# A change to a kernel

A Trainium2 kernel in raw Bass. Each change is traced through the code before it is run; then its result is given, and at the end why.

## The inputs

From the reference program:

~~~python
kernel_name = 'mk_flamingo_gated_d1_seqx_r8_84c938'
~~~

The reference program's inputs, by name, type and shape:

~~~text
x: float32 [32, 128, 128]
ctx_1024: float32 [32, 128, 128]
g_xattn: float32 [1]
g_ffn: float32 [1]
L0_xattn_W_qkv: float32 [128, 384]
L0_xattn_b_qkv: float32 [384]
L0_xattn_W_out: float32 [128, 128]
L0_xattn_b_out: float32 [128]
L0_ffn_Wg: float32 [128, 8]
L0_ffn_W1: float32 [8, 128, 512]
L0_ffn_b1: float32 [8, 512]
L0_ffn_W2: float32 [8, 512, 128]
L0_ffn_b2: float32 [8, 128]
~~~

## The kernel

This version passes the check below. Parts that the changes do not touch are left out, as marked.

~~~python
import struct
from contextlib import ExitStack
import concourse.bass as bass
from concourse import mybir
F32 = mybir.dt.float32
BF16 = mybir.dt.bfloat16
U32 = mybir.dt.uint32
ALU = mybir.AluOpType
ACT = mybir.ActivationFunctionType
AX = mybir.AxisListType
P = 128
GB = 4
# ... lines 13 to 17 left out
def flamingo_kernel(nc, x, ctx_in, g_xattn, g_ffn, w_qkv, b_qkv, w_out, b_out, wg, w1, b1, w2, b2, consts, out):
    B, L, D = x.shape
    E, _, F = w1.shape
    T = B * L
    CAP = -(-T // E)
    DE = D + E
    HEADS = 16
    HD = D // HEADS
    HV = 32
    SCALE = float(HD) ** -0.5
    NG = B // GB
    GT = GB * L
    SLOTS = len(Q_PARTS)
    HALF = P // 2
    HH = HEADS // 2
    KR = HALF - 2
    FC = F // P
    ET = CAP // P
    NONE = 2 * T
    FIRST, LAST = -8, 4 * (NG - 1) + 11
    assert L == P and D == P and CAP == 4 * P and F == 4 * P and E == 8
    with ExitStack() as ctx:
        def sb(name, shape, dt=F32):
            return ctx.enter_context(nc.sbuf_tensor(name, shape, dt))
        def ps(name, banks=2):
            return ctx.enter_context(nc.psum_tensor(name, [P, banks, 512], F32))
        def sem(name):
            return ctx.enter_context(nc.semaphore(name))
        def sem2(name):
            return [sem(name + "0"), sem(name + "1")]
        rec_dram = nc.dram_tensor("rec_dram", (T, REC), F32).ap()
        S = ps("S")
        TS = ps("TS")
        O = ps("O", 1)
        M = ps("M", 1)
        X = ps("X")
        cst = sb("cst", [P, 2 * P + GB * E + B])
        ident = cst[:, 0:P]
# ... lines 56 to 58 left out
        ones_b = sb("ones_b", [P, P], BF16)
# ... lines 60 to 63 left out
        bq_s = sb("bq_s", [P, 1])
        bv = sb("bv", [P, D])
        wout = sb("wout", [P, D])
        wout_g = sb("wout_g", [P, DE])
# ... lines 68 to 73 stand in the diff
        gains = sb("gains", [P, 2])
        tg = sb("tg", [P, 2])
        pool_c = sb("pool_c", [P, 3, GB])
        zeros = sb("zeros", [P, REC])
# ... lines 78 to 81 left out
        cT = [sb(f"cT{i}", [P, GT]) for i in range(2)]
# ... lines 83 to 93 left out
        qp = [sb(f"qp{i}", [P, HH, GT], BF16) for i in range(3)]
        kp = [sb(f"kp{i}", [P, HH, GT], BF16) for i in range(3)]
        vals = [sb(f"vals{i}", [P, GB, HEADS, HV]) for i in range(2)]
# ... lines 97 to 108 left out
        rec = [sb(f"rec{i}", [P, GB, D + DE]) for i in range(3)]
        lmax = sb("lmax", [P, GB])
        ldif = sb("ldif", [P, GB, E])
        lexp = sb("lexp", [P, GB, E])
        lsum = sb("lsum", [P, GB])
# ... lines 114 to 124 stand in the diff
        w2s = [sb(f"w2s{i}", [P, FC, D]) for i in range(2)]
        b1_all = sb("b1_all", [P, E, FC])
        b2_all = sb("b2_all", [P, E, D])
# ... lines 128 to 131 left out
        xeT = [sb(f"xeT{i}", [P, CAP]) for i in range(2)]
# ... lines 133 to 137 left out
        s_cst, s_wqkv, s_bias, s_late = sem("s_cst"), sem("s_wqkv"), sem("s_bias"), sem("s_late")
        s_zero, s_vset, s_tanh, s_pset, s_gain = sem("s_zero"), sem("s_vset"), sem("s_tanh"), sem("s_pset"), sem("s_gain")
        x_in = [sem(f"x_in{i}") for i in range(NG)]
        c_in, m_in = sem2("c_in"), sem2("m_in")
        q_in, k_in = [sem(f"q_in{i}") for i in range(3)], [sem(f"k_in{i}") for i in range(3)]
        x1_out = [sem(f"x1_out{i}") for i in range(3)]
        sent = [sem(f"sent{i}") for i in range(3)]
        p_cT, p_xT, p_q, p_k, p_v = sem("p_cT"), sem("p_xT"), sem("p_q"), sem("p_k"), sem("p_v")
        g_zero = sem("g_zero")
        g_vals, a_pad, v_pad, g_pad = sem("g_vals"), sem("a_pad"), sem("v_pad"), sem("g_pad")
        p_back, a_O = sem("p_back"), sem("a_O")
        p_S, p_m, p_T, p_O, p_oT, p_at = sem("p_S"), sem("p_m"), sem("p_T"), sem("p_O"), sem("p_oT"), sem("p_at")
        p_xl, p_pos, p_wm, p_wT, p_wl = sem("p_xl"), sem("p_pos"), sem("p_wm"), sem("p_wT"), sem("p_wl")
# ... lines 151 to 162 stand in the diff
        g_fence, a_qf, a_kf = sem("g_fence"), sem("a_qf"), sem("a_kf")
        q_rest, k_rest = sem("q_rest"), sem("k_rest")
        w1_in, w2_in, xe_in, xr_in, fin_out = sem2("w1_in"), sem2("w2_in"), sem2("xe_in"), sem2("xr_in"), sem2("fin_out")
        b12_in, v_b1 = sem("b12_in"), sem("v_b1")
        p_eT, p_H, p_Y = sem("p_eT"), sem("p_H"), sem("p_Y")
        a_eT, a_H, v_H, v_gate2, v_tok, v_res, v_fin = (sem("a_eT"), sem("a_H"), sem("v_H"), sem("v_gate2"), sem("v_tok"),
                                                        sem("v_res"), sem("v_fin"))
# ... lines 170 to 174 left out
        def is_batch(n):
            return 0 <= n < B
        def is_group(g):
            return 0 <= g < NG
        BATCH_TASKS = ("m", "at", "back", "oT")
        def x_tasks(c):
            j, g = c % GB, c // GB
            first = {1: ("v", g), 2: ("cT", g + 2), 3: ("k", g + 2)}.get(j)
            third = {0: ("xl", g), 1: ("pos", g - 2)}.get(j)
            if g + 2 == 0:
                first, third = (first, ("k", 0)) if j == 2 else (None if j == 3 else first, third)
            second = {2: ("xT", g + 2), 3: ("q", g + 2)}.get(j)
# ... lines 187 to 189 left out
            ok = lambda t: t is not None and (is_batch(t[1]) if t[0] in BATCH_TASKS else is_group(t[1]))
            return [[t for t in bank if ok(t)] for bank in (bank0, bank1, bank2)]
        before = {}
        for bank in range(3):
            last = None
            for c in range(FIRST, LAST + 1):
# ... lines 196 to 202 stand in the diff
        oT_out = M[:, 0, 2 * L:3 * L]
        o_out = O[:, 0, 0:2 * L]
        def bank_free(eng, name, idx):
            t = before[(name, idx)]
            if t is not None:
                eng.wait_ge(emptied[t[0]], t[1] + 1)
        def split(eng, ops, side, H):
# ... lines 210 to 214 left out
            ops.tensor_tensor(rest[side][:], full[side][:], first, ALU.subtract)
            ops.tensor_tensor(parts[side][p][:, 1, :], full[side][:], first, ALU.subtract).then_inc((q_rest, k_rest)[side], 1)
            eng.wait_ge((q_rest, k_rest)[side], H + 1)
            ops.tensor_tensor(parts[side][p][:, 2, :], rest[side][:], parts[side][p][:, 1, :],
                              ALU.subtract).then_inc((q_split, k_split)[side], 1)
# ... lines 220 to 225 stand in the diff
        block = ctx.enter_context(nc.Block())
        @block.sync
        def _(sp):
# ... lines 229 to 232 left out
            for i in range(2):
                for a in range(2):
                    at = i * D + a * HALF
                    sp.dma_start(bqk[a * HALF:(a + 1) * HALF, i:i + 1],
                                 b_qkv[at:at + HALF].rearrange("(h d o) -> d h o", d=HD, o=1),
                                 allow_slow_non_contiguous=True).then_inc(s_bias, 16)
            sp.dma_start(gains[:, 0:1], g_xattn.rearrange("(a n) -> a n", a=1).broadcast_to([P, 1])).then_inc(s_gain, 16)
            sp.dma_start(gains[:, 1:2], g_ffn.rearrange("(a n) -> a n", a=1).broadcast_to([P, 1])).then_inc(s_gain, 16)
# ... lines 241 to 244 left out
            def late_loads():
                sp.dma_start(wg_sb[:], wg).then_inc(s_wg, 16)
                sp.dma_start(x_sb[:, GB:2 * GB, 0:D], x_v[:, GB:2 * GB, :]).then_inc(x_in[1], 16)
                sp.dma_start(bv[:], b_qkv[2 * D:3 * D].rearrange("(a n) -> a n", a=1).broadcast_to([P, D])).then_inc(s_late, 16)
                sp.dma_start(bout[:], b_out.rearrange("(a n) -> a n", a=1).broadcast_to([P, D])).then_inc(s_late, 16)
                sp.dma_start(wout[:], w_out).then_inc(s_late, 16)
# ... lines 251 to 274 left out
            def step(c):
                j, g = c % GB, c // GB
                loads, stores = j == 0 and is_group(g + 2), j == 0 and is_group(g - 2)
                if is_batch(c - 1):
# ... lines 279 to 281 left out
                    for i in range(2):
                        sp.wait_ge((a_m, v_m)[i], c)
                        sp.dma_start(qp[G % 3][KR + i:P:HALF, :, t0:t0 + L], mrow[p][:, i, :]).then_inc(m_in[p], 16)
# ... lines 285 to 290 left out
                if stores:
                    sp.wait_ge(v_x1, GB * (g - 2) + GB)
                    sl = bass.ds((g - 2) * GB, GB)
                    sp.dma_start(out_v[:, sl, :], rec[(g - 2) % 3][:, :, D:2 * D]).then_inc(x1_out[(g - 2) % 3], 16)
# ... lines 295 to 303 left out
                if c == B + 2:
# ... lines 305 to 309 left out
                    sp.dma_start(b2_all[:], b2.rearrange("(a e) n -> a (e n)", a=1).broadcast_to([P, E * D])).then_inc(b12_in, 16)
# ... lines 311 to 315 left out
            for p in range(3):
                sp.wait_ge(sent[p], zeros_sent(p) + 16 * GB * len(range(p, NG, 3)))
# ... lines 318 to 333 left out
            for p in range(3):
                sp.wait_ge(x1_out[p], 16 * len(range(p, NG, 3)))
# ... lines 336 to 338 left out
        def _(pe):
            def group_task(name, idx):
                bank_free(pe, name, idx)
                if name == "cT":
                    pe.wait_ge(c_in[idx % 2], 16 * (idx // 2) + 16)
                    if idx == 0:
                        pe.wait_ge(s_cst, 16)
                    for k in range(GB):
                        mm = nc.tensor.transpose(X[:, 1, k * L:(k + 1) * L], c_sb[idx % 2][:, k, :], ident)
                    mm.then_inc(p_cT, 1)
                elif name == "xT":
                    pe.wait_ge(a_xn, idx + 1)
                    for k in range(GB):
                        mm = nc.tensor.transpose(X[:, 0, k * L:(k + 1) * L], xn[:, k, :], ident)
                    mm.then_inc(p_xT, 1)
                elif name == "k":
                    pe.wait_ge(a_cT, idx + 1)
                    if idx == 0:
                        pe.wait_ge(s_vset, 1)
                    nc.tensor.matmul(X[:, 1, :], wk_dh[:], cT[idx % 2][:], start=True, stop=True).then_inc(p_k, 1)
                elif name == "q":
                    pe.wait_ge(a_xT, idx + 1)
                    nc.tensor.matmul(X[:, 0, :], wq_dh[:], xnT[idx % 2][:], start=True, stop=True).then_inc(p_q, 1)
                elif name == "v":
                    for k in range(GB):
                        mm = nc.tensor.matmul(X[:, 1, k * L:(k + 1) * L], cT[idx % 2][:, k * L:(k + 1) * L],
                                              wqkv[:, 2 * D:3 * D], start=True, stop=True)
                    mm.then_inc(p_v, 1)
                elif name == "xl":
                    if idx == 0:
                        pe.wait_ge(v_wgc, 1)
                    for k in range(GB):
                        mm = nc.tensor.matmul(X[:, 1, k * E:(k + 1) * E], xnT[idx % 2][:, k * L:(k + 1) * L], wg_c[:],
                                              start=True, stop=True)
# ... lines 373 to 384 stand in the diff
                if u == 0 and n % GB == 0:
                    pe.wait_ge(q_in[b], 16 * SLOTS * (n // GB // 3 + 1))
                    pe.wait_ge(k_in[b], 16 * SLOTS * (n // GB // 3 + 1))
                for a in range(2):
                    rows = slice(a * HALF, a * HALF + KR)
                    if 2 * n + u >= 1:
                        pe.wait_ge(v_red, 2 * (2 * n + u) - 1 + a)
                    for i in range(4):
                        h = 4 * u + i
                        mm = nc.tensor.matmul(S[:, a, i * L:(i + 1) * L], qp[b][rows, h, t0:t0 + L], kp[b][rows, h, t0:t0 + L],
                                              start=True, stop=True)
                    mm.then_inc(p_S, 1)
            def shifted(n, u):
# ... lines 398 to 400 left out
                for a in range(2):
                    rows = slice(a * HALF, (a + 1) * HALF)
                    if 2 * n + u >= 1:
                        pe.wait_ge(a_exp, 2 * (2 * n + u) - 1 + a)
                    for i in range(4):
                        h = 4 * u + i
                        mm = nc.tensor.matmul(TS[:, a, i * L:(i + 1) * L], kp[b][rows, h, t0:t0 + L], qp[b][rows, h, t0:t0 + L],
                                              start=True, stop=True)
                    mm.then_inc(p_T, 1)
            def values(n, u, a):
                G, k = n // GB, n % GB
# ... lines 412 to 418 stand in the diff
                        pe.wait_ge(v_wl, 1)
                for i in range(4):
                    h = 8 * a + 4 * u + i
                    mm = nc.tensor.matmul(o_out[i * HV:(i + 1) * HV, u * L:(u + 1) * L], vals[G % 2][:, k, h, :],
                                          prob[n % 2][:, h * L:(h + 1) * L], start=(a == 0), stop=(a == 1))
                if u == 1 and a == 1:
                    mm.then_inc(p_O, 1)
            def step(c):
# ... lines 427 to 429 left out
                at_q = {0: [t for t in groups if t[0] in ("v", "cT") or t[0] == "k" and j == 3], 1: [],
                        2: [t for t in groups if t[0] in ("xT", "q", "xl") or t[0] == "k" and j == 2],
                        3: [t for t in groups if t[0] == "pos"]}
                if is_batch(c):
                    scores(c, 0)
                if is_batch(c - 2):
                    shifted(c - 2, 0)
                if is_batch(c - 1):
                    bank_free(pe, "m", c - 1)
                    pe.wait_ge(v_red, 4 * c)
                    nc.tensor.transpose(m_out, negm[(c - 1) % 2][:], ident).then_inc(p_m, 1)
                for t in at_q[0]:
                    group_task(t[0], t[1])
                if is_batch(c - 5):
                    bank_free(pe, "at", c - 5)
                    pe.wait_ge(a_oT, c - 4)
# ... lines 446 to 459 stand in the diff
                    shifted(c - 2, 1)
                for t in at_q[2]:
# ... lines 462 to 482 stand in the diff
                    pe.wait_ge(v_wT, 1)
                    nc.tensor.matmul(O[:, 0, 0:E], outT[:, 0, :], wg_c[:], start=True, stop=True)
                    nc.tensor.matmul(O[:, 0, E:2 * E], outT[:, 1, :], wg_c[:], start=True, stop=True).then_inc(p_wl, 1)
            run_steps(step)
            def turn(e):
# ... lines 488 to 490 left out
                for t in range(ET):
                    mm = nc.tensor.transpose(S[:, e % 2, t * P:(t + 1) * P], xe[e % 2][:, t, 0:D], ident)
                mm.then_inc(p_eT, 1)
            def hidden(e):
                pe.wait_ge(a_eT, e + 1)
                pe.wait_ge(w1_in[e % 2], 16 * (e // 2) + 16)
                for f in range(FC):
                    if e >= 1:
                        pe.wait_ge(a_H if f % 2 == 0 else v_H, 2 * (e - 1) + f // 2 + 1)
                    bank = (TS[:, 0, :], O[:, 0, :], TS[:, 1, :], M[:, 0, :])[f]
                    nc.tensor.matmul(bank, w1s[e % 2][:, f * P:(f + 1) * P], xeT[e % 2][:], start=True, stop=True).then_inc(p_H, 1)
            def outputs(e):
# ... lines 503 to 505 left out
                for h in range(2):
                    if e >= 1:
                        pe.wait_ge(v_fin, 2 * (e - 1) + h + 1)
                    for i in range(ET // 2):
                        t = h * (ET // 2) + i
                        for f in range(FC):
                            mm = nc.tensor.matmul(X[:, h, i * P:(i + 1) * P], hid[e % 2][:, f, t * P:(t + 1) * P],
                                                  w2s[e % 2][:, f, :], start=(f == 0), stop=(f == FC - 1))
                    mm.then_inc(p_Y, 1)
            pe.wait_ge(w1_in[0], 16)
            pe.wait_ge(v_red, 4 * B)
            for _ in range(6):
                nc.tensor.matmul(S[:, 1, :], ident, w1s[0][:], start=True, stop=True)
# ... lines 519 to 532 left out
        def _(act):
            def proj(side, H):
# ... lines 535 to 537 left out
                bias = bq_s[:, 0:1] if side == 0 else bqk[:, 1:2]
                nc.scalar.activation(full[side][:], X[:, side, :], ACT.Identity, bias=bias,
                                     scale=(SCALE, 1.0)[side]).then_inc((a_qf, a_kf)[side], 1)
            def first_part(side, H):
                act.wait_ge((a_qf, a_kf)[side], H + 1)
                if H >= 2:
                    act.wait_ge((q_in, k_in)[side][(H - 2) % 3], 16 * SLOTS * ((H - 2) // 3 + 1))
                nc.scalar.activation(parts[side][H % 2][:, 0, :], full[side][:], ACT.Copy).then_inc((a_q, a_k)[side], 1)
            def normed1(H, ks):
                if ks[0] == 0:
                    act.wait_ge(g_nm, H + 1)
                    if H >= 1:
                        act.wait_ge(p_xT, H)
                for k in ks:
# ... lines 552 to 557 stand in the diff
                act.wait_ge(p_T, 2 * (2 * n + u) + a + 1)
                first = (2 * a + u) * 4 * L
                nc.scalar.activation(prob[n % 2][:, first:first + 4 * L], TS[:, a, :], ACT.Exp).then_inc(a_exp, 1)
            def step(c):
                j, g = c % GB, c // GB
                if is_batch(c - 4):
                    n = c - 4
                    act.wait_ge(p_O, n + 1)
                    if n >= 2:
                        act.wait_ge(p_back, n - 1)
                    nc.scalar.activation(oraw[n % 2][:], o_out, ACT.Copy).then_inc(a_O, 1)
                if is_batch(c - 2):
                    exps(c - 2, 0, 0)
                if is_batch(c - 1):
# ... lines 572 to 575 left out
                    nc.scalar.activation(mrow[n % 2][:, 0, :], m_out, ACT.Copy).then_inc(a_m, 1)
                if is_batch(c - 2):
                    exps(c - 2, 0, 1)
                if j == (2 if g + 2 else 1) and is_group(g + 2):
                    H = g + 2
                    act.wait_ge(p_cT, H + 1)
                    if H >= 2:
                        act.wait_ge(p_v, H - 1)
                    nc.scalar.activation(cT[H % 2][:], X[:, 1, :], ACT.Copy).then_inc(a_cT, 1)
                if c == -6:
                    act.wait_ge(s_bias, 64)
                if j == (3 if g + 2 else 2) and is_group(g + 2):
# ... lines 588 to 590 left out
                if j == 2 and is_group(g + 2) and g + 2 != 0:
                    normed1(g + 2, (2, 3)).then_inc(a_xn, 1)
                if c == -5:
                    act.wait_ge(s_vset, 2)
# ... lines 595 to 600 stand in the diff
                    exps(c - 2, 1, 0)
                    exps(c - 2, 1, 1)
                if j == 2 and is_group(g + 2):
                    H = g + 2
# ... lines 605 to 607 left out
                    nc.scalar.activation(xnT[H % 2][:], X[:, 0, :], ACT.Copy).then_inc(a_xT, 1)
                if j == 3 and is_group(g + 2):
                    proj(0, g + 2)
                if j == 3 and is_group(g + 2) and g + 2 != 0:
                    first_part(1, g + 2)
                if j == 3 and is_group(g + 2):
                    first_part(0, g + 2)
                if is_batch(c - 4):
# ... lines 616 to 619 left out
                    nc.scalar.activation(onT[n % 2][:], oT_out, ACT.Copy).then_inc(a_oT, 1)
                if j == 1 and g + 2 == 0:
                    normed1(0, (0, 1, 2, 3)).then_inc(a_xn, 1)
                elif c == -3:
                    normed1(1, (0, 1))
                if j == 1 and is_group(g - 2):
                    G = g - 2
                    act.wait_ge(g_ldif, G + 1)
                    nc.scalar.activation(rec[G % 3][:, :, 2 * D + 1], token_code[:, G * GB:(G + 1) * GB], ACT.Copy)
                    nc.scalar.activation(lexp[:], ldif[:], ACT.Exp).then_inc(a_lexp, 1)
            nc.scalar.memzero(qp[0][:]).then_inc(a_pad, 1)
            run_steps(step)
            def expert(e):
                p = e % 2
# ... lines 634 to 636 left out
                nc.scalar.activation(xeT[p][:], S[:, p, :], ACT.Copy).then_inc(a_eT, 1)
                for f in (0, 2):
# ... lines 639 to 641 left out
                    nc.scalar.activation(hid[p][:, f, :], TS[:, f // 2, :], ACT.Relu, bias=b1_act[p][:, 0, f:f + 1]).then_inc(a_H, 1)
                if e < E - 1:
                    load_b1(e + 1)
            def load_b1(e):
                nc.scalar.activation(b1_act[e % 2][:], b1_all[:, bass.ds(e, 1), :], ACT.Copy)
# ... lines 647 to 651 left out
        def _(dve):
            V = nc.vector
            def fence(i):
                return V.tensor_reduce(fence_v[:, i:i + 1], ident[:, 0:4], AX.X, ALU.max)
            def top(n, u):
                if n >= 2 and u == 0:
                    dve.wait_ge(p_m, n - 1)
                for a in range(2):
                    dve.wait_ge(p_S, 2 * (2 * n + u) + a + 1)
                    first = a * HH + 4 * u
                    V.tensor_reduce(negm[n % 2][:, first:first + 4], S[:, a, :].rearrange("p (h k) -> p h k", k=L),
                                    AX.X, ALU.max, negate=True).then_inc(v_red, 1)
# ... lines 664 to 670 stand in the diff
                    dve.wait_ge(v_on, n)
                V.reciprocal(rl[:].rearrange("p (a h) -> p a h", a=2), o[:, :, :, HD]).then_inc(v_rl, 1)
# ... lines 673 to 678 stand in the diff
                                         rl[:, a * HH:(a + 1) * HH].unsqueeze(2).broadcast_to([P, HH, HD]), ALU.mult)
                mm.then_inc(v_on, 1)
            def residual(n):
                dve.wait_ge(p_at, n + 1)
                dve.wait_ge(g_xb, n // GB + 1)
                G, row1 = n // GB, rec[n // GB % 3][:, n % GB, D:D + DE]
                if n % GB == 0 and G >= 3:
                    dve.wait_ge(sent[G % 3], zeros_sent(G % 3) + 16 * GB * (G // 3))
                    dve.wait_ge(x1_out[G % 3], 16 * (G // 3))
# ... lines 688 to 709 stand in the diff
            def x_logits(H):
                dve.wait_ge(p_xl, H + 1)
# ... lines 712 to 730 stand in the diff
                lgs = rec[G % 3][:, :, 2 * D:2 * D + E]
# ... lines 732 to 745 stand in the diff
                V.tensor_tensor(mask[:], iota, choice[:].unsqueeze(2).broadcast_to([P, GB, E]), ALU.is_equal).then_inc(v_mask, 1)
            PLACE = 2
            def positions(G):
                dve.wait_ge(p_pos, G + 1)
                V.tensor_tensor(at_e[:].rearrange("p k e -> p (k e)"), X[:, 1, 0:GB * E],
                                mask[:].rearrange("p k e -> p (k e)"), ALU.mult).then_inc(v_pos, 1)
            def place(G):
                def done(i):
                    dve.wait_ge(v_place, PLACE * G + i)
                dve.wait_ge(v_pos, G + 1)
                dve.wait_ge(a_lexp, G + 1)
# ... lines 757 to 763 stand in the diff
                V.tensor_tensor(slot[G % 3][:], base[:], over[:], ALU.add).then_inc(v_slot, 1)
            def place_last(G):
                def done(i):
                    dve.wait_ge(v_place, PLACE * G + i)
# ... lines 768 to 774 stand in the diff
                dve.wait_ge(a_lexp, G + 1)
                V.tensor_reduce(lsum[:], lexp[:], AX.X, ALU.add).then_inc(v_xn2, 1)
                dve.wait_ge(v_xn2, 1)
                V.reciprocal(rec[G % 3][:, :, 2 * D], lsum[:])
                dve.wait_ge(g_nm2, 1)
                for k in range(GB):
                    V.scalar_tensor_tensor(rec[G % 3][:, k, 0:D], rec[G % 3][:, k, D:2 * D], rs2[:, 1, k:k + 1],
                                           nm2[:, k:k + 1].broadcast_to([P, D]), ALU.mult, ALU.add).then_inc(v_last, 1)
            def ones_in(i):
                V.memset(kp[i][:].rearrange("p h n -> p (h n)").bitcast(F32), ONES_B).then_inc(v_pad, 1)
            def weights():
                dve.wait_ge(s_wqkv, 16)
                V.tensor_copy(wk_dh[:].rearrange("p (a d h) -> p a d h", a=2, d=HD),
                              wqkv[:, D:2 * D].rearrange("p (a h d) -> p a d h", a=2, d=HD))
                V.tensor_copy(wq_dh[:].rearrange("p (a d h) -> p a d h", a=2, d=HD),
                              wqkv[:, 0:D].rearrange("p (a h d) -> p a d h", a=2, d=HD)).then_inc(s_vset, 1)
            def step(c):
                j, g = c % GB, c // GB
                if j == 2 and is_group(g - 2):
                    positions(g - 2)
                if is_batch(c):
# ... lines 796 to 813 stand in the diff
                    x_logits(g)
                if j == 0 and is_group(g - 2):
                    route(g - 2)
                if j == 2 and is_group(g - 2) and g - 2 < NG - 1:
                    place(g - 2)
                if j == 2 and g - 2 == NG - 1:
                    place_last(NG - 1)
                if c == -6:
                    split(dve, V, 1, 0)
                    moments1(1)
# ... lines 824 to 826 left out
                if c == -8:
                    moments1(0)
                if j == 3 and is_group(g + 3) and g + 3 >= 2:
                    moments1(g + 3)
                    gathered1(g + 3)
                if c == -7:
                    dve.wait_ge(s_bias, 64)
                    V.tensor_scalar(bq_s[:], bqk[:, 0:1], SCALE, None, ALU.mult).then_inc(s_vset, 1)
# ... lines 835 to 837 left out
            for c in range(FIRST, LAST + 1):
                if c == -4:
                    ones_in(2)
# ... lines 841 to 847 stand in the diff
                    dve.wait_ge(s_late, 48)
                    dve.wait_ge(s_tanh, 1)
# ... lines 850 to 855 stand in the diff
                if c == 1:
                    dve.wait_ge(p_wl, 1)
                    V.tensor_copy(wout_g[:, D:DE], O[:, 0, 0:E])
                    V.tensor_copy(bout_g[:, D:DE], O[:, 0, E:2 * E]).then_inc(v_wl, 1)
            def relus(e):
                p = e % 2
                for f in (1, 3):
# ... lines 863 to 869 left out
                    V.tensor_scalar(hid[p][:, f, :], (O if f == 1 else M)[:, 0, :], b1_dve[p][:, 0, f:f + 1], 0.0, ALU.add, ALU.max).then_inc(v_H, 1)
            def load_b1(e):
                return V.tensor_copy(b1_dve[e % 2][:], b1_all[:, bass.ds(e, 1), :])
            def residual2(e):
# ... lines 874 to 877 left out
                V.tensor_scalar(gate2[p][:], xr[p][:, :, D], tg[:, 1:2], None, ALU.mult).then_inc(v_gate2, 1)
                V.tensor_scalar(tok[p][:], xr[p][:, :, D + 1], -1.0, float(NONE), ALU.mult, ALU.add).then_inc(v_tok, 1)
                dve.wait_ge(v_gate2, e + 1)
                for t in range(ET):
                    mm = V.scalar_tensor_tensor(fin[p][:, t, :], b2_all[:, e, :], gate2[p][:, t:t + 1],
                                                xr[p][:, t, 0:D], ALU.mult, ALU.add)
                mm.then_inc(v_res, 1)
            def finish(e, h):
# ... lines 886 to 888 left out
                for i in range(ET // 2):
                    t = h * (ET // 2) + i
                    mm = V.scalar_tensor_tensor(fin[p][:, t, :], X[:, h, i * P:(i + 1) * P], gate2[p][:, t:t + 1],
                                                fin[p][:, t, :], ALU.mult, ALU.add)
                mm.then_inc(v_fin, 1)
# ... lines 894 to 906 left out
        def _(pool):
            G_ = nc.gpsimd
            def fence():
                return G_.tensor_tensor(fence_p[:], pool_c[:, 0, 0:1], pool_c[:, 0, 0:1], ALU.add).then_inc(g_fence, 1)
            def root(H, mv, rs, ready, e):
                pool.wait_ge(ready, H + 1)
                G_.tensor_tensor(rs[:, 0, :], mv[:, :, 1], pool_c[:, 0, :], ALU.add).then_inc(e, 1)
                pool.wait_ge(e, H + 1)
                return G_.tensor_tensor(rs[:, 1, :], rs[:, 0, :], pool_c[:, 1, :], ALU.pow)
            def statistics1(H):
                pool.wait_ge(v_mv1, H + 1)
# ... lines 918 to 920 left out
                G_.tensor_tensor(neg1[:], mv1[:, :, 0], pool_c[:, 2, :], ALU.mult).then_inc(g_neg, 1)
                root(H, mv1, rs1, v_mv1, g_e1).then_inc(g_rs1, 1)
                pool.wait_ge(g_neg, H + 1)
                pool.wait_ge(g_rs1, H + 1)
                G_.tensor_tensor(nm1[:], neg1[:], rs1[:, 1, :], ALU.mult).then_inc(g_nm, 1)
                if H >= 2:
# ... lines 927 to 934 stand in the diff
                pool.wait_ge(v_mv2, G + 1)
                G_.tensor_tensor(neg2[:], mv2[:, :, 0], pool_c[:, 2, :], ALU.mult).then_inc(g_neg2, 1)
                root(G, mv2, rs2, v_mv2, g_e2).then_inc(g_rs2, 1)
                pool.wait_ge(g_neg2, 1)
                pool.wait_ge(g_rs2, G + 1)
                G_.tensor_tensor(nm2[:], neg2[:], rs2[:, 1, :], ALU.mult).then_inc(g_nm2, 1)
                scaled(G)
            def norm2(G):
                to, spread = rec[G % 3][:, :, 0:D], [P, GB, D]
                if G >= 1:
                    pool.wait_ge(g_ldif, G)
                root(G, mv2, rs2, v_mv2, g_e2).then_inc(g_rs2, 1)
                scaled(G)
                G_.tensor_tensor(to, rec[G % 3][:, :, D:2 * D], mv2[:, :, 0:1].broadcast_to(spread), ALU.subtract).then_inc(g_sub2, 1)
                pool.wait_ge(g_rs2, G + 1)
                pool.wait_ge(g_sub2, G + 1)
                G_.tensor_tensor(to, to, rs2[:, 1, :].unsqueeze(2).broadcast_to(spread), ALU.mult).then_inc(g_xn2, 1)
            def scatter(G, k):
                p = G % 3
                if k == 0:
# ... lines 955 to 957 left out
                    if G < NG - 1:
                        pool.wait_ge(g_xn2, G + 1)
                    pool.wait_ge(v_slot, G + 1)
                    if G == NG - 1:
                        pool.wait_ge(g_fence, NG - 1)
                    fence()
                if G == NG - 1:
                    pool.wait_ge(v_last, k + 1)
                G_.indirect_dma_start(rec_dram, bass.IndirectOffsetOnAxis(slot[p][:, k:k + 1], 0), rec[p][:, k, 0:REC], None,
                                      bounds_check=T - 1, oob_is_err=False).then_inc(sent[p], 16)
            def step(c):
                j, g = c % GB, c // GB
                if j == 0 and is_group(g + 2) and g + 2 >= 2:
                    statistics1(g + 2)
                if j == 0 and is_group(g - 2):
                    if g - 2 < NG - 1:
# ... lines 974 to 978 left out
                if c == -7:
                    for i in (1, 2):
                        G_.memset(qp[i][:].rearrange("p h n -> p (h n)").bitcast(F32), 0.0).then_inc(g_pad, 1)
                for i in ((c - 1,) if 0 <= c - 1 < ZEROED else ()):
# ... lines 983 to 988 stand in the diff
                    pool.wait_ge(v_xl, H + 1)
                    if H == 0:
                        pool.wait_ge(v_wl, 1)
                    rows = x_sb[:, H * GB:(H + 1) * GB, :]
                    G_.tensor_tensor(rows, rows, bout_g[:].unsqueeze(1).broadcast_to([P, GB, DE]), ALU.add).then_inc(g_xb, 1)
                if j == 3 and is_group(g + 2) and g + 2 != 0:
                    split(pool, G_, 1, g + 2)
                if j < 3 and is_group(g - 3) and g - 3 < NG - 2:
                    pool.wait_ge(v_x1, min(c - 4, B))
                    scatter(g - 3, j + 1)
                if j >= 2 and g - 2 == NG - 2:
                    for k in range(GB // 2):
                        scatter(NG - 2, (j - 2) * (GB // 2) + k)
                elif j == 3 and g - 2 == NG - 1:
                    for k in range(GB):
                        scatter(NG - 1, k)
                elif j == 3 and is_group(g - 2):
                    scatter(g - 2, 0)
            def zero_records(i):
                pool.dma_start(rec_dram[i * (T // ZEROED):(i + 1) * (T // ZEROED), :].rearrange("(p a) c -> p a c", p=P),
                               zeros[:].unsqueeze(1).broadcast_to([P, T // P // ZEROED, REC])).then_inc(sent[i % 3], 16)
            G_.memset(mean_w[:], 1.0 / D).then_inc(g_mean, 1)
            G_.memset(pool_c[:, 0, :], EPS)
            G_.memset(pool_c[:, 2, :], -1.0)
            G_.memset(pool_c[:, 1, :], -0.5).then_inc(s_pset, 1)
            G_.memset(zeros[:], 0.0).then_inc(s_zero, 1)
            pool.wait_ge(s_zero, 1)
            for i in range(2):
                G_.memset(vals[i][:], 0.0).then_inc(g_zero, 1)
            pool.wait_ge(g_zero, 2)
            for i in range(2):
                for a in range(2):
                    one = a * (HV // 2) + HD
                    G_.memset(vals[i][:, :, a * HH:(a + 1) * HH, one:one + 1], 1.0).then_inc(g_vals, 1)
            pool.wait_ge(s_pset, 1)
            run_steps(step)
            def rows_out(e, h):
                p = e % 2
                pool.wait_ge(v_fin, 2 * e + h + 1)
                if h == 0:
                    pool.wait_ge(v_tok, e + 1)
                    pool.wait_ge(g_fence, NG + e)
                    fence()
                for i in range(ET // 2):
                    t = h * (ET // 2) + i
                    G_.indirect_dma_start(out_rows, bass.IndirectOffsetOnAxis(tok[p][:, t:t + 1], 0), fin[p][:, t, :], None,
                                          bounds_check=T - 1, oob_is_err=False).then_inc(fin_out[p], 16)
            for p in range(3):
                pool.wait_ge(x1_out[p], 16 * len(range(p, NG, 3)))
# ... lines 1038 to 1064 left out
~~~

## The check

Each version is built for the chip and then run in the instruction-level simulator with its race detector on. The run must end, and the outputs must be finite and agree with the reference within bounds. A version can fail by a data race, a semaphore race, a deadlock, NaN or inf, wrong values, a read of memory that it has not written, or a refusal by the build. The simulator fills memory that was never written with NaN and refuses most reads of bytes that still belong to an earlier tile.

## Change 1, to the kernel above

~~~diff
--- before.py
+++ after.py
@@ -68,6 +68,7 @@
         bout = sb("bout", [P, D])
         bout_g = sb("bout_g", [P, DE])
         outT = sb("outT", [P, 2, P])
+        bvT = sb("bvT", [P, P])
         wg_sb = sb("wg_sb", [P, E])
         wg_c = sb("wg_c", [P, E])
         mean_w = sb("mean_w", [P, P])
@@ -114,11 +115,11 @@
         cand = sb("cand", [P, GB, E])
         choice = sb("choice", [P, GB])
         mask = sb("mask", [P, GB, E], BF16)
-        seen = sb("seen", [P, E], BF16)
-        seen_g = sb("seen_g", [P, E])
+        seen = sb("seen", [P, GB, E], BF16)
         at_e = sb("at_e", [P, GB, E])
         loc = sb("loc", [P, GB])
         over = sb("over", [P, GB])
+        none_c = sb("none_c", [P, GB])
         base = sb("base", [P, GB])
         slot = [sb(f"slot{i}", [P, GB], U32) for i in range(3)]
         w1s = [sb(f"w1s{i}", [P, F]) for i in range(2)]
@@ -151,12 +152,14 @@
         a_cT, a_xT, a_q, a_k, a_m = sem("a_cT"), sem("a_xT"), sem("a_q"), sem("a_k"), sem("a_m")
         a_exp, a_oT, a_lexp = sem("a_exp"), sem("a_oT"), sem("a_lexp")
         g_neg2, g_nm2, v_xn2, v_last = sem("g_neg2"), sem("g_nm2"), sem("v_xn2"), sem("v_last")
+        p_bvT, v_bvT, p_bvo, v_bvo, a_v = sem("p_bvT"), sem("v_bvT"), sem("p_bvo"), sem("v_bvo"), sem("a_v")
+        v_seen0, g_seen = sem("v_seen0"), sem("g_seen")
         s_wg, g_mean, v_wgc, v_wT, v_wl, v_xl, g_sd, g_sub2, g_neg, g_nm, g_ldif = (sem("s_wg"), sem("g_mean"), sem("v_wgc"), sem("v_wT"), sem("v_wl"),
                                                              sem("v_xl"), sem("g_sd"), sem("g_sub2"), sem("g_neg"), sem("g_nm"), sem("g_ldif"))
-        v_st1, v_mv1, v_v, v_red, v_m = (sem("v_st1"), sem("v_mv1"), sem("v_v"), sem("v_red"), sem("v_m"))
+        v_st1, v_mv1, v_red, v_m = (sem("v_st1"), sem("v_mv1"), sem("v_red"), sem("v_m"))
         a_xn = sem("a_xn")
         v_rl, v_on, v_x1, v_st2, v_mv2, g_xn2 = sem("v_rl"), sem("v_on"), sem("v_x1"), sem("v_st2"), sem("v_mv2"), sem("g_xn2")
-        v_lraw, v_route, v_mask, v_pos, v_place, v_slot = (sem("v_lraw"), sem("v_route"), sem("v_mask"),
+        g_lraw, v_route, v_mask, v_pos, v_place, v_slot = (sem("g_lraw"), sem("v_route"), sem("v_mask"),
                                                                 sem("v_pos"), sem("v_place"), sem("v_slot"))
         g_e1, g_rs1, g_e2, g_rs2, g_xb, q_split, k_split = (sem("g_e1"), sem("g_rs1"), sem("g_e2"), sem("g_rs2"), sem("g_xb"),
                                                            sem("q_split"), sem("k_split"))
@@ -196,7 +199,7 @@
                 for t in x_tasks(c)[bank]:
                     before[t] = last
                     last = t
-        emptied = {"v": v_v, "cT": a_cT, "k": a_kf, "xl": v_xl, "pos": v_pos, "xT": a_xT, "q": a_qf,
+        emptied = {"v": a_v, "cT": a_cT, "k": a_kf, "xl": v_xl, "pos": v_pos, "xT": a_xT, "q": a_qf,
                    "m": v_m, "at": v_x1, "back": v_on, "oT": a_oT}
         m_out = M[0:HEADS, 0, 0:P]
         back_out = M[:, 0, 0:2 * L]
@@ -220,6 +223,7 @@
         ZEROED = 8
         def zeros_sent(p):
             return 16 * len(range(p, ZEROED, 3))
+        ROUTE = 4
         def run_steps(step_fn):
             for c in range(FIRST, LAST + 1):
                 step_fn(c)
@@ -373,12 +377,15 @@
                     mm.then_inc(p_xl, 1)
                 elif name == "pos":
                     pe.wait_ge(v_mask, idx + 1)
+                    if idx >= 1:
+                        pe.wait_ge(g_seen, idx)
                     nc.tensor.matmul(X[:, 1, 0:GB * E], before_b[:], mask[:].rearrange("p k e -> p (k e)"), start=True, stop=False)
                     for k in range(GB - 1):
                         nc.tensor.matmul(X[:, 1, (k + 1) * E:GB * E], ones_b[:],
                                          mask[:, k:k + 1, :].broadcast_to([P, GB - 1 - k, E]), start=False, stop=False)
-                    mm = nc.tensor.matmul(X[:, 1, 0:GB * E], ones_b[:], seen[:].unsqueeze(1).broadcast_to([P, GB, E]),
-                                          start=False, stop=True)
+                    for k in range(GB):
+                        mm = nc.tensor.matmul(X[:, 1, 0:GB * E], ones_b[:], seen[:, k:k + 1, :].broadcast_to([P, GB, E]),
+                                              start=False, stop=(k == GB - 1))
                     mm.then_inc(p_pos, 1)
             def scores(n, u):
                 b, t0 = n // GB % 3, (n % GB) * L
@@ -412,7 +419,7 @@
                 pe.wait_ge(a_exp, 2 * (2 * n + u) + a + 1)
                 if u == 0 and a == 0:
                     if k == 0:
-                        pe.wait_ge(v_v, G + 1)
+                        pe.wait_ge(a_v, G + 1)
                     if n >= 1:
                         pe.wait_ge(a_O, n)
                     else:
@@ -446,14 +453,13 @@
                     nc.tensor.matmul(X[:, 0, 0:DE], onT[(c - 5) % 2][:], wout_g[:], start=True, stop=True).then_inc(p_at, 1)
                 if is_batch(c - 3):
                     values(c - 3, 0, 0)
+                    values(c - 3, 0, 1)
                 if is_batch(c - 4):
                     bank_free(pe, "back", c - 4)
                     pe.wait_ge(a_O, c - 3)
                     for u in range(2):
                         mm = nc.tensor.transpose(back_out[:, u * L:(u + 1) * L], oraw[(c - 4) % 2][:, u * L:(u + 1) * L], ident)
                     mm.then_inc(p_back, 1)
-                if is_batch(c - 3):
-                    values(c - 3, 0, 1)
                 if is_batch(c):
                     scores(c, 1)
                 if is_batch(c - 2):
@@ -462,21 +468,27 @@
                     group_task(t[0], t[1])
                 if is_batch(c - 3):
                     values(c - 3, 1, 0)
+                    values(c - 3, 1, 1)
                 for t in at_q[3]:
                     group_task(t[0], t[1])
                 if is_batch(c - 4):
                     bank_free(pe, "oT", c - 4)
                     pe.wait_ge(v_on, c - 3)
                     nc.tensor.transpose(oT_out, on[(c - 4) % 2][:], ident).then_inc(p_oT, 1)
-                if is_batch(c - 3):
-                    values(c - 3, 1, 1)
                 if c == -6:
                     pe.wait_ge(s_wg, 16)
                     pe.wait_ge(g_mean, 1)
                     nc.tensor.matmul(O[:, 0, 0:E], mean_w[:], wg_sb[:], start=True, stop=True).then_inc(p_wm, 1)
+                if c == -2:
+                    pe.wait_ge(s_late, 48)
+                    pe.wait_ge(v_wgc, 1)
+                    nc.tensor.transpose(O[:, 0, 0:P], bv[:], ident).then_inc(p_bvT, 1)
+                if c == -1:
+                    pe.wait_ge(s_vset, 3)
+                    pe.wait_ge(v_bvT, 1)
+                    nc.tensor.matmul(O[:, 0, P:2 * P], bvT[:], wout_g[:, 0:D], start=True, stop=True).then_inc(p_bvo, 1)
                 if c == 0:
-                    pe.wait_ge(s_vset, 3)
-                    pe.wait_ge(v_wgc, 1)
+                    pe.wait_ge(v_bvo, 1)
                     nc.tensor.transpose(O[:, 0, 0:P], wout_g[:, 0:D], ident)
                     nc.tensor.transpose(O[:, 0, P:2 * P], bout_g[:, 0:D], ident).then_inc(p_wT, 1)
                 if c == 1:
@@ -552,6 +564,17 @@
                     row = x_sb[:, H * GB + k, 0:D]
                     mm = nc.scalar.activation(xn[:, k, :], row, ACT.Identity, bias=nm1[:, k:k + 1], scale=rs1[:, 1, k:k + 1])
                 return mm
+            def value_rows(G):
+                act.wait_ge(p_v, G + 1)
+                if G == 0:
+                    act.wait_ge(g_vals, 4)
+                if G >= 2:
+                    act.wait_ge(p_O, GB * (G - 2) + GB)
+                for a in range(2):
+                    to = vals[G % 2][:, :, a * HH:(a + 1) * HH, a * (HV // 2):a * (HV // 2) + HD]
+                    val = X[:, 1, :].rearrange("p (k h d) -> p k h d", k=GB, d=HD)[:, :, a * HH:(a + 1) * HH, :]
+                    mm = nc.scalar.activation(to, val, ACT.Copy)
+                mm.then_inc(a_v, 1)
             def exps(n, u, a):
                 if n >= 2 and u == 0 and a == 0:
                     act.wait_ge(p_O, n - 1)
@@ -595,6 +618,8 @@
                 if c == -4:
                     act.wait_ge(s_gain, 32)
                     nc.scalar.activation(tg[:], gains[:], ACT.Tanh).then_inc(s_tanh, 1)
+                if j == 1 and is_group(g):
+                    value_rows(g)
                 if j == 1 and is_group(g + 2) and g + 2 >= 2:
                     normed1(g + 2, (0, 1))
                 if is_batch(c - 2):
@@ -664,7 +689,7 @@
             def lower_part(n):
                 dve.wait_ge(a_m, n + 1)
                 V.tensor_tensor(mrow[n % 2][:, 1, :], m_out, mrow[n % 2][:, 0, :], ALU.subtract).then_inc(v_m, 1)
-            def normalise(n):
+            def normalise(n, G):
                 o = back_out.rearrange("p (h a v) -> p a h v", a=2, v=HV // 2)
                 dve.wait_ge(p_back, n + 1)
                 if n >= 1:
@@ -673,6 +698,8 @@
                 dve.wait_ge(v_rl, n + 1)
                 if n >= 2:
                     dve.wait_ge(p_oT, n - 1)
+                if G is not None:
+                    moments2_ready(G)
                 for a in range(2):
                     mm = V.tensor_tensor(on[n % 2][:, a * HALF:(a + 1) * HALF].rearrange("p (h d) -> p h d", d=HD),
                                          o[:, a, :, 0:HD],
@@ -688,22 +715,31 @@
                 V.tensor_tensor(row1, X[:, 0, 0:DE], x_sb[:, n, :], ALU.add).then_inc(v_x1, 1)
                 dve.wait_ge(v_x1, n + 1)
                 V.bn_stats(st2[:, n % GB, :], row1[:, 0:D]).then_inc(v_st2, 1)
-            def moments2(G):
+            def moments2_ready(G):
                 dve.wait_ge(v_st2, GB * G + GB)
                 if G >= 1:
                     dve.wait_ge(g_xn2, G)
+            def moments2(G):
+                if G == NG - 1:
+                    moments2_ready(G)
+                    fence(1)
                 for k in range(GB):
                     mm = V.bn_aggr(mv2[:, k, :], st2[:, k, :])
                 mm.then_inc(v_mv2, 1)
-            def moments1(H):
+            def moments1_ready(H):
                 if H >= 1:
                     dve.wait_ge(a_xn, H)
                 dve.wait_ge(x_in[H], 16)
+            def moments1(H):
+                if H <= 2:
+                    moments1_ready(H)
+                    fence(2)
                 for k in range(GB):
                     mm = V.bn_stats(st1[:, k, :], x_sb[:, H * GB + k, 0:D])
                 mm.then_inc(v_st1, 1)
             def gathered1(H):
                 dve.wait_ge(v_st1, H + 1)
+                fence(4)
                 for k in range(GB):
                     mm = V.bn_aggr(mv1[:, k, :], st1[:, k, :])
                 mm.then_inc(v_mv1, 1)
@@ -712,19 +748,6 @@
                 dve.wait_ge(g_sd, H + 1)
                 V.tensor_tensor(x_sb[:, H * GB:(H + 1) * GB, D:DE], X[:, 1, 0:GB * E].rearrange("p (k e) -> p k e", e=E),
                                 sd1[H % 2][:].unsqueeze(2).broadcast_to([P, GB, E]), ALU.mult).then_inc(v_xl, 1)
-            def value_rows(G):
-                dve.wait_ge(p_v, G + 1)
-                if G == 0:
-                    dve.wait_ge(g_vals, 4)
-                if G >= 2:
-                    dve.wait_ge(p_O, GB * (G - 2) + GB)
-                for a in range(2):
-                    to = vals[G % 2][:, :, a * HH:(a + 1) * HH, a * (HV // 2):a * (HV // 2) + HD]
-                    val = X[:, 1, :].rearrange("p (k h d) -> p k h d", k=GB, d=HD)[:, :, a * HH:(a + 1) * HH, :]
-                    bias = bv[:, a * HALF:(a + 1) * HALF].rearrange("p (h d) -> p h d", d=HD)
-                    mm = V.tensor_tensor(to, val, bias.unsqueeze(1).broadcast_to([P, GB, HH, HD]), ALU.add)
-                mm.then_inc(v_v, 1)
-            ROUTE = 4
             def route(G):
                 def done(i):
                     dve.wait_ge(v_route, ROUTE * G + i)
@@ -732,14 +755,13 @@
                 dve.wait_ge(v_x1, GB * G + GB)
                 if G >= 1:
                     dve.wait_ge(v_slot, G)
+                    dve.wait_ge(g_seen, G)
+                    dve.wait_ge(g_ldif, G)
                 V.tensor_reduce(lmax[:], lgs, AX.X, ALU.max).then_inc(v_route, 1)
-                V.tensor_reduce(seen_g[:], mask[:].rearrange("p k e -> p e k"), AX.X, ALU.add)
                 done(1)
                 V.tensor_tensor(cand[:], lgs, lmax[:].unsqueeze(2).broadcast_to([P, GB, E]), ALU.is_lt).then_inc(v_route, 1)
-                V.tensor_tensor(ldif[:], lgs, lmax[:].unsqueeze(2).broadcast_to([P, GB, E]), ALU.subtract).then_inc(v_lraw, 1)
                 done(2)
                 V.scalar_tensor_tensor(cand[:], cand[:], float(E), iota, ALU.mult, ALU.add).then_inc(v_route, 1)
-                V.tensor_tensor(seen[:], seen[:], seen_g[:], ALU.add)
                 done(3)
                 V.tensor_reduce(choice[:], cand[:], AX.X, ALU.min).then_inc(v_route, 1)
                 done(4)
@@ -757,7 +779,7 @@
                 V.tensor_reduce(loc[:], at_e[:], AX.X, ALU.add)
                 V.tensor_reduce(lsum[:], lexp[:], AX.X, ALU.add).then_inc(v_place, 1)
                 done(1)
-                V.tensor_scalar(over[:], loc[:], float(CAP), float(NONE), ALU.is_ge, ALU.mult)
+                V.scalar_tensor_tensor(over[:], loc[:], float(CAP), none_c[:], ALU.is_ge, ALU.mult)
                 V.scalar_tensor_tensor(base[:], choice[:], float(CAP), loc[:], ALU.mult, ALU.add).then_inc(v_place, 1)
                 V.reciprocal(rec[G % 3][:, :, 2 * D], lsum[:])
                 done(2)
@@ -768,7 +790,7 @@
                 dve.wait_ge(v_pos, G + 1)
                 V.tensor_reduce(loc[:], at_e[:], AX.X, ALU.add).then_inc(v_place, 1)
                 done(1)
-                V.tensor_scalar(over[:], loc[:], float(CAP), float(NONE), ALU.is_ge, ALU.mult)
+                V.scalar_tensor_tensor(over[:], loc[:], float(CAP), none_c[:], ALU.is_ge, ALU.mult)
                 V.scalar_tensor_tensor(base[:], choice[:], float(CAP), loc[:], ALU.mult, ALU.add).then_inc(v_place, 1)
                 done(2)
                 V.tensor_tensor(slot[G % 3][:], base[:], over[:], ALU.add).then_inc(v_slot, 1)
@@ -796,18 +818,18 @@
                     top(c, 0)
                 if is_batch(c - 1):
                     lower_part(c - 1)
-                if j == 1 and is_group(g):
-                    value_rows(g)
                 if is_batch(c - 5):
                     residual(c - 5)
                 if is_batch(c - 4):
-                    normalise(c - 4)
+                    normalise(c - 4, g - 2 if j == 0 and is_group(g - 2) else None)
                 if j == 0 and is_group(g - 2):
                     moments2(g - 2)
                 if c == -7:
                     gathered1(0)
                 if c == -7:
                     weights()
+                if j == 3 and 2 < g + 3 < NG:
+                    moments1_ready(g + 3)
                 if is_batch(c):
                     top(c, 1)
                 if j == 0 and is_group(g):
@@ -841,7 +863,8 @@
                     V.tensor_copy(before_b[:], cst[:, P:2 * P])
                     V.memset(ones_b[:], 1.0)
                     V.memset(mask[:], 0.0)
-                    V.memset(seen[:], 0.0)
+                    V.memset(none_c[:], float(NONE))
+                    V.memset(seen[:], 0.0).then_inc(v_seen0, 1)
                     dve.wait_ge(p_wm, 1)
                     dve.wait_ge(s_wg, 16)
                     V.tensor_tensor(wg_c[:], wg_sb[:], O[:, 0, 0:E], ALU.subtract).then_inc(v_wgc, 1)
@@ -850,6 +873,13 @@
                     V.tensor_scalar(wout_g[:, 0:D], wout[:], tg[:, 0:1], None, ALU.mult)
                     V.tensor_scalar(bout_g[:, 0:D], bout[:], tg[:, 0:1], None, ALU.mult).then_inc(s_vset, 1)
                 step(c)
+                if c == -2:
+                    dve.wait_ge(p_bvT, 1)
+                    V.tensor_copy(bvT[:], O[:, 0, 0:P]).then_inc(v_bvT, 1)
+                if c == -1:
+                    dve.wait_ge(p_bvo, 1)
+                    dve.wait_ge(s_vset, 3)
+                    V.tensor_tensor(bout_g[:, 0:D], O[:, 0, P:2 * P], bout_g[:, 0:D], ALU.add).then_inc(v_bvo, 1)
                 if c == 0:
                     dve.wait_ge(p_wT, 1)
                     V.tensor_copy(outT[:].rearrange("p i n -> p (i n)"), O[:, 0, 0:2 * P]).then_inc(v_wT, 1)
@@ -927,8 +957,13 @@
                     pool.wait_ge(v_xl, H - 1)
                 G_.tensor_tensor(sd1[H % 2][:], rs1[:, 0, :], rs1[:, 1, :], ALU.mult).then_inc(g_sd, 1)
             def scaled(G):
-                pool.wait_ge(v_lraw, G + 1)
+                pool.wait_ge(v_route, ROUTE * G + 1)
+                if G >= 1:
+                    pool.wait_ge(a_lexp, G)
+                G_.tensor_tensor(ldif[:], rec[G % 3][:, :, 2 * D:2 * D + E], lmax[:].unsqueeze(2).broadcast_to([P, GB, E]),
+                                 ALU.subtract).then_inc(g_lraw, 1)
                 pool.wait_ge(g_rs2, G + 1)
+                pool.wait_ge(g_lraw, G + 1)
                 G_.tensor_tensor(ldif[:], ldif[:], rs2[:, 1, :].unsqueeze(2).broadcast_to([P, GB, E]), ALU.mult).then_inc(g_ldif, 1)
             def statistics2(G):
                 pool.wait_ge(g_ldif, G)
@@ -983,6 +1018,11 @@
                     zero_records(i)
                 if j == 1 and is_group(g + 1) and g + 1 != 0:
                     split(pool, G_, 0, g + 1)
+                if j == 2 and is_group(g - 2) and g - 2 < NG - 1:
+                    pool.wait_ge(p_pos, g - 1)
+                    if g == 2:
+                        pool.wait_ge(v_seen0, 1)
+                    G_.tensor_tensor(seen[:], seen[:], mask[:], ALU.add).then_inc(g_seen, 1)
                 if j == 2 and is_group(g):
                     H = g
                     pool.wait_ge(a_xn, H + 1)
~~~

### Trace

1. The diff in order:
 - `bvT` [P,P] is added. `seen` grows to [P,GB,E] bf16, `seen_g` goes, `none_c` [P,GB] comes.
 - Semaphores `p_bvT, v_bvT, p_bvo, v_bvo, a_v, v_seen0, g_seen` are new; `v_v` becomes `a_v`, `v_lraw` becomes `g_lraw`.
 - PE: `pos` waits `g_seen` and runs GB matmuls over `seen`; `values` calls are regrouped; bank O gains a bias transpose at c=-2 and a matmul at c=-1.
 - `value_rows` moves from DVE to ACT, without the bias add.
 - DVE: moments waits move and fences are added; `route` loses the `ldif` subtract and the `seen` work; `over` uses `none_c`; bias work follows steps -2 and -1.
 - Pool: `scaled` makes `ldif`; a `seen` add runs at j==2.

2. Is the folded value bias right? `bv` is broadcast over partitions, so its transpose has bvT[d,p]=b[d]. The product with `wout_g[:, 0:D]` gives b·wout·tanh on every row. Softmax weights sum to 1 after `normalise`, so adding this to `bout_g` replaces adding `bv` to the values. The c=0 transpose of `bout_g` waits `v_bvo`, so the extra E columns include it.

3. Bank O during setup. At c=-2 PE waits `v_wgc` (DVE has read the mean) and `s_late` 48, which covers `bv`, `bout` and `wout`. At c=-1 it waits `v_bvT`, and `s_vset` 3 for `wout_g`. At c=0 it waits `v_bvo`, DVE's last read of O. The DVE add has one PSUM input and one SBUF input, so it is legal. No cycle: DVE issues the `bvT` copy after step(-2) and PE needs it in step -1.

4. `values` order. For n=c-3 the sequence stays (0,0),(0,1),(1,0),(1,1), with start on a==0 and stop on a==1 for each u. The u=1 start clears bits over a half already completed, and the Trainium skill's PSUM page says data stay. The `a_exp` counts up to 4n+4 come from ACT step n+2=c-1, so the earlier calls do not wait on something later.

5. `value_rows` on ACT at c=4g+1. It waits `p_v` g+1; PE issues `v` in at_q[0], before `shifted(c-2, 1)`, while ACT runs it before `exps(c-2, 1, ...)`. No loop. `p_O` 4G-4 means batch 4G-5, finished at step 4G-2. Overwriting bank X[:,1] is guarded by `"v": a_v`, and the first `values` of a group waits `a_v` G+1. The `g_vals` 4 wait moved along with the function.

6. `seen`. For group 0 Pool waits `p_pos` 1 and `v_seen0`, then adds `mask`. `pos` 1 waits `g_seen` 1; `route(1)` waits `g_seen` 1 before overwriting `mask`. The next Pool add waits `p_pos` 2, which follows PE's wait on `g_seen` 1, so the in-place read-after-write is ordered. The last add is group NG-2, giving NG-1 increments; `pos` NG-1 asks for exactly NG-1. Summing over k in the matmuls restores the per-expert count.

7. Moments. `moments2_ready(G)` sits inside `normalise(c-4, ...)` at c=4(G+2), so c-4=4G+4 must be a batch. G=NG-2 gives B-4, fine; G=NG-1 gives B, not a batch, and `if G == NG - 1` covers it. `residual(4G+3)` comes before `normalise` in the same step, so `v_st2` 4G+4 is already issued. `moments1_ready` runs for H from 3 to NG-1 by `2 < g + 3 < NG`, and `H <= 2` covers the rest. The width of `fence_v` is left out.

8. `none_c` is set at c=-4 on DVE, long before `place(0)`; its product is 0 or NONE, as before.

9. The removed subtract carried an order. Before, `ldif` was written on DVE after `cand` and signalled `v_lraw`; Pool's `scaled` waited for it, and `g_ldif` then passed it to ACT. ACT does `act.wait_ge(g_ldif, G + 1)` and writes `rec[G % 3][:, :, 2 * D + 1]`. That column lies inside `lgs = rec[G % 3][:, :, 2 * D:2 * D + E]`, which DVE's `cand` instruction reads. Now `scaled` waits only `v_route` 4G+1, the increment of the `lmax` reduce; `cand` carries 4G+2. What orders the `cand` read before ACT's write?

10. A middle trip, c=4g+1, G=g-2. Before that write, ACT copies `oT_out` for batch c-4, which needs PE's transpose after `pe.wait_ge(v_on, c - 3)`. That `v_on` is from `normalise(c-4)` in DVE step 4g+1, later in the DVE queue than `route(g-2)` of step 4g. DVE is strict FIFO, and `cand` has completed anyway because `done(2)` follows it. So the read is ordered, though the ACT wait on `p_oT` is among lines left out. For G=NG-2, c=B+1 and c-4=B-3 is still a batch: closed likewise.

11. The last trip, G=NG-1: `route` is in DVE step B+4 and ACT's write in step B+5. There c-4=B+1, c-2=B+3 and c-1=B+4 are not batches, and no groups g or g+2 remain. ACT's step B+4 also has no batch c-4=B. Thus the only wait ahead of the write after `route` begins is `g_ldif` NG. On Pool, `statistics2(NG-1)` waits `g_ldif` NG-1, `v_mv2` NG (from `moments2`, ahead of `route`), `g_e2` (in `root`), `g_neg2`, `g_rs2`, and then `scaled` waits `v_route` 4(NG-1)+1, `a_lexp` NG-1 and its own `g_lraw`. None reaches 4(NG-1)+2. After `lmax`, DVE reads column 2D+1 in `cand` while the chain Pool subtract, Pool multiply, ACT copy may write it. Nothing orders the pair.

12. Does another semaphore close it? `v_mask` and `v_slot` are later but ACT waits on neither here. `place_last` waits `a_lexp`, which protects the reciprocal into column 2D, not the `cand` read against ACT. The suspicion stands. Timing favours `cand` finishing first, since two Pool instructions lie between, so values would probably remain right; only the order is missing.

13. Remaining `scaled` hazards: `ldif` is rewritten after `a_lexp` G, and `lmax` is rewritten after `g_ldif` G in `route`. Both close. SBUF growth is about 600 bytes; the total cannot be formed.

14. Weighing: the bias fold, `seen` chain and bank O reuse hold. The single fault is the unordered `cand` read against ACT's token write for the last group. It is absent from the synchronisation on every schedule, so a detector that follows orderings should report a data race; a timing-only one could let it pass.

Verdict before the run: it fails with a data race (chance of passing: 33 in 100).

### Result

The version failed with a data race.

~~~text
RaceCondition: Single-core race (core 0)
WRITE(rec1) without proper synchronization with prior op READ(rec1) which is DVE instruction #547, but this WRITE is only synchronized with DVE instructions through #546.
Prior Instruction I-5523 : DVE TensorTensor wait:S[v_route]>=29 out=[dt.float32@cand_set:[[32, 128], [1, 32]]] in=[dt.float32@rec1_set+256:[[1056, 128], [264, 4], [1, 8]], dt.float32@lmax_set:[[4, 128], [1, 4], [0, 8]]] op=AluOpType.is_lt  update:S[v_route]++1
Current Instruction I-4320 : ACT Activation wait:S[g_ldif]>=8 out=[dt.float32@rec1_set+257:[[1056, 128], [264, 4]]] in=[dt.float32@cst_set+316:[[320, 128], [1, 4]], 0, 1, 0] func=ActivationFunctionType.Copy 
~~~

## Trying a fix

Step 11 found it. `v_route>=29` is the wait of `cand` for G=7, DVE #547; ACT's `g_ldif>=8` write to `rec1` at +257 reaches only #546, through Pool's wait in `scaled`. That wait must cover `cand`; mending it restores the removed subtract's order.

~~~diff
--- before.py
+++ after.py
@@ -958,5 +958,5 @@
                 G_.tensor_tensor(sd1[H % 2][:], rs1[:, 0, :], rs1[:, 1, :], ALU.mult).then_inc(g_sd, 1)
             def scaled(G):
-                pool.wait_ge(v_route, ROUTE * G + 1)
+                pool.wait_ge(v_route, ROUTE * G + 2)
                 if G >= 1:
                     pool.wait_ge(a_lexp, G)
~~~

With the count at 4G+2, Pool starts the subtract after `cand`, and `g_ldif` carries that order to ACT's write for every group. The later increments of `v_route` follow `done(2)`, so they come after the counted ones. `route` waits for nothing from Pool between the reduce and `cand`, so no cycle arises. No memory or semaphore is added. The remaining risk is a second fault behind this one, likely only in left-out lines or in the moved waits. Chance of passing: 88 in 100.

The patched version passed the check.

The run confirms that waiting for `cand` closes the reported pair; the patched version was not run on a chip. The patch cures the fault, but gives up the overlap of Pool's `ldif` subtract with `cand`, two reads that need no order between them. So "That wait must cover `cand`" is too strong: ACT could itself wait for `v_route` at `ROUTE * G + 2` before its token write.

## Why change 1 failed

The rule comes from the message: a write must be ordered after every earlier read of its bytes. Before the change, the DVE subtract behind `cand` signalled `v_lraw`, so `g_ldif` reached ACT already carrying that read.

The Trainium skill's overview calls unsynchronised engine access a real hazard. If ACT won, a token code would replace one logit and `choice` could be wrong; two Pool instructions stand in between, so whether a chip loses this race is unclear (not run).

The trace in hindsight. Step 11 decided it: for group NG-1 nothing before ACT's write waits for 4(NG-1)+2, which is 30 with NG=8. The result settles the doubt of step 14: the detector reported the pair although step 12 expected `cand` to finish first. Step 10 leaned on an ACT wait for `p_oT` in left-out lines, and step 11 on left-out lines for Pool's call of `statistics2` for the last group. The message bears out step 11's conclusion, and the patched version passed with the count raised to 4G+2 in `scaled`.

To carry over. When an instruction moves to another engine, list the earlier reads and writes its old semaphore also ordered, and check the last iterations, where other chains that happened to cover them have ended.
